# A change to a kernel

A Trainium2 kernel in raw Bass. Each change is traced through the code before it is run; then its result is given, and at the end why.

## The inputs

From the reference program:

~~~python
kernel_name = 'mk_cond_seq_d1_seqx_r2_a43de0'
~~~

The reference program's inputs, by name, type and shape:

~~~text
x: float32 [16, 512, 512]
cond_1024: float32 [16, 512]
mask_BxSxSx11_ik0: int32 [16, 512, 512, 11]
L0_cond_W_self: float32 [512, 1024]
L0_cond_b_self: float32 [512]
L0_cond_w_bias: float32 [11]
L0_cond_b_bias: float32 []
L0_cond_Wq: float32 [2, 512, 512]
L0_cond_bq: float32 [2, 512]
L0_cond_Wk: float32 [2, 512, 512]
L0_cond_bk: float32 [2, 512]
L0_cond_Wout: float32 [2, 16, 32, 512]
L0_cond_bout: float32 [2, 512]
~~~

## The kernel

This version passes the check below. Parts that the changes do not touch are left out, as marked.

~~~python
from contextlib import ExitStack
import concourse.bass as bass
import numpy as np
from concourse import mybir
F32 = mybir.dt.float32
F32R = mybir.dt.float32r
I32 = mybir.dt.int32
ALU = mybir.AluOpType
ACT = mybir.ActivationFunctionType
AX_X = mybir.AxisListType.X
P = 128
F = 512
FC = F // P
N = 512
T = N // P
M = 20
L = 11
H = 16
DH = F // H
D = 2
H4 = P // DH
HG = H // H4
GD = HG * D
BLK = H4 * M
S = GD * BLK
SH = S // 2
QG = HG * H4
MA = 16
MR = M - MA
WC = HG + 1
XL = 2
FL = 1
G2 = HG // 2
GU = FC * G2
LG = 3
VD = H4 + HG
NEG = -9000000000000000.0
SCALE = 1.0 / np.sqrt(DH)
def build(nc, B, a, out):
    KV = B * M
    VB_ROWS = (P // M) * M
    v_chunks = [(r, min(VB_ROWS, KV - r)) for r in range(0, KV, VB_ROWS)]
    with ExitStack() as ctx:
        def sb(name, shape, dt=F32, stack=ctx):
            return stack.enter_context(nc.sbuf_tensor(name, shape, dt))
        def sem(name):
            return ctx.enter_context(nc.semaphore(name))
        gen = ctx.enter_context(nc.psum_tensor("gen", [P, 2, 512], F32))
        aff = ctx.enter_context(nc.psum_tensor("aff", [P, 2, 2, 512], F32))
        tp = ctx.enter_context(nc.psum_tensor("tp", [P, 2, 512], F32))
# ... lines 51 to 53 left out
        wb = sb("wb", [P, L + 1])
# ... lines 55 to 62 left out
        xn = sb("xn", [P, 2, F])
        rsum, nzc = sb("rsum", [P, T]), sb("nzc", [P, T])
        bd = sb("bd", [P, GD, 2, H4, M])
        msk = sb("msk", [P, T, D, M, L], I32)
        prod = sb("prod", [P, T, D * M, L])
        bx = sb("bx", [P, T, D, M])
        neg = sb("neg", [P, T, D, M])
        cb = sb("cb", [P, S])
        khc = sb("khc", [P, 2, GD, M])
        mx = sb("mx", [P, T, D * QG])
        ssum = sb("ssum", [P, T, D * QG])
        rcp = sb("rcp", [P, T, D * QG])
        xh, xl = sb("xh", [P, FC, N], F32R), sb("xl", [P, FC, N], F32R)
        def slots(*held):
            made = {}
            for k in range(max(len(h) for h in held)):
                with ExitStack() as own:
                    for n, h in enumerate(held):
                        name, shape, dt = h[min(k, len(h) - 1)]
                        made.setdefault(name, sb(name if k < len(h) else f"{name}_held{k}", shape, dt, own))
            return made
# ... lines 84 to 119 left out
        kh_dram = nc.dram_tensor("kh_scratch", (P, B * GD * M), F32, kind="Internal").ap()
        c_dram = nc.dram_tensor("c_scratch", (B, S), F32, kind="Internal").ap()
        va_dram = nc.dram_tensor("va_scratch", (B, H4 * D, MA, HG * 2 * DH), F32, kind="Internal").ap()
        vr_dram = nc.dram_tensor("vr_scratch", (B, MR * H4 * D, HG, 2 * DH), F32, kind="Internal").ap()
        nz_dram = nc.dram_tensor("nz_scratch", (B, N), F32, kind="Internal").ap()
        s_small, s_q_in, s_w1, s_w2, s_kvx = sem("small_in"), sem("q_in"), sem("w1_in"), sem("w2_in"), sem("kvx_in")
        s_wk, s_wo, s_wq, s_id = sem("wk_in"), sem("wo_in"), sem("wq_in"), sem("ident_in")
        s_zero, s_w1h, s_w1l, s_kvh, s_kvl = sem("zeroed"), sem("w1_high"), sem("w1_low"), sem("kvx_high"), sem("kvx_low")
        s_wkh, s_wkl, s_woh, s_wol = sem("wk_high"), sem("wk_low"), sem("wo_high"), sem("wo_low")
        s_onesr, s_q, s_qb = sem("ones_set"), sem("q_ready"), sem("qb_done")
        s_kvs, s_kvnz, s_kvq = sem("kv_sums"), sem("kv_nonzero"), sem("kv_query")
        s_sfk, s_sfkf, s_sfkh, s_sfkl = sem("kv_feat"), sem("kv_feat_full"), sem("kv_feat_high"), sem("kv_feat_low")
        s_kp, s_k, s_cp, s_c4 = sem("k_ready"), sem("k_done"), sem("bqk_ready"), sem("bqk_done")
# ... lines 133 to 135 left out
        s_xin = sem("x_in")
        s_out = [sem("out_stored0"), sem("out_stored1")]
        s_mskin, s_khin, s_cin, s_vin = sem("mask_in"), sem("kh_in"), sem("bqk_in"), sem("v_in")
        s_xn0, s_xnin, s_rsum, s_nzc, s_nzst, s_nzin = (sem("rows0_in"), sem("rows_in"), sem("row_sums"), sem("nonzero_rows"), sem("nonzero_stored"),
                                                 sem("nonzero_in"))
        s_xh, s_xl = sem("x_high_done"), sem("x_low_done")
        s_sf, s_sfq, s_sfh, s_sfl, s_sfl2 = (sem("sf_ready"), sem("sf_query_added"), sem("sf_high_done"), sem("sf_low_done"),
                                              sem("sf_low_done2"))
# ... lines 144 to 146 left out
        s_sub, s_exp, s_sum, s_rcp, s_wr, s_w = (sem("shifted"), sem("exp_done"), sem("sum_done"),
                                           sem("recip_done"), sem("rest_weights_done"), sem("weights_done"))
        s_tp, s_wth, s_wtl = sem("transposed"), sem("wt_high_done"), sem("wt_low_done")
        s_vz, s_vr, s_pv, s_u, s_relu, s_ya, s_y = (sem("v_zeroed"), sem("v_rest_done"), sem("attn_ready"), sem("sum_sf_done"),
                                        sem("relu_done"), sem("x_added"), sem("out_done"))
        s_prod, s_vred, s_cond, s_neg, s_mk, s_bx = (sem("label_prod"), sem("label_sum"), sem("cond_done"),
                                                     sem("neg_done"), sem("label_bias_done"), sem("bias_done"))
        block = ctx.enter_context(nc.Block())
        SMALL = 9
        U0 = HG
        KEYS = ((1, 3), (1, 3), (1, 3), (0, 1))
        def g_part(g, u):
            f, k = u // G2, u % G2
            return g[:, f].rearrange("p b (g e) -> p g b e", g=HG)[:, 2 * k:2 * k + 2]
        def g_bank(u):
            return aff[:, u % G2, :, 0:SH].rearrange("p g (b e) -> p g b e", b=2)
        def pv_bank(j):
            return aff[:, j // 2, j % 2, :]
        def chunk(b, c):
            return b * WC + c
        def batches(eng, body):
            if B > 2:
                with eng.Fori(0, B // 2 - 1) as i:
                    for par in range(2):
                        body(i * 2 + par, par, i, 2)
            body(B - 2, 0, B // 2 - 1, 1)
            body(B - 1, 1, B // 2 - 1, 0)
        @block.sync
        def _(sp):
            def load_x(b):
                sp.dma_start(x[:].rearrange("p c n -> p (c n)"), a["x"][bass.ds(b, 1)].rearrange("o p c n -> p (o c n)")).then_inc(s_xin, 16)
            def load_rows(b, half):
                sp.dma_start(xn[:], a["xn"][bass.ds(b, 1), :, 2 * half:2 * half + 2].rearrange("o p t f -> p (o t) f")).then_inc(s_xnin, 16)
            def store_nonzero(b):
                sp.wait_ge(s_nzc, b + 1)
                sp.dma_start(nz_dram[bass.ds(b, 1)].rearrange("o (p t) -> p (o t)", p=P), nzc[:]).then_inc(s_nzst, 16)
            def load_nonzero(b):
                sp.wait_ge(s_nzst, b * 16 + 16)
                sp.dma_start(nz[:], nz_dram[bass.ds(b, 1)].to_broadcast([P, N])).then_inc(s_nzin, 16)
            def load_mask(b):
                sp.dma_start(msk[:].rearrange("p t d m l -> p t (d m l)"),
                             a["mask"][bass.ds(b, 1)].rearrange("o t p e -> p (o t) e")).then_inc(s_mskin, 16)
            def load_k(pair):
                sp.dma_start(khc[:].rearrange("p b g m -> p (b g m)"),
                             kh_dram[:, bass.ds(pair * (2 * GD * M), 2 * GD * M)]).then_inc(s_khin, 16)
            def load_c(b):
                sp.dma_start(cb[:], c_dram[bass.ds(b, 1)].to_broadcast([P, S])).then_inc(s_cin, 16)
            def load_v(b):
                own = va_dram[bass.ds(b, 1)].rearrange("o (h d) m (k e) -> h (o d m) k e", h=H4, e=DH)
                for h in range(H4):
                    r = h * D * MA
                    sp.dma_start(va[r:r + D * MA, :, :, h].rearrange("p g t e -> p (g t) e").bitcast(F32), own[h]).then_inc(s_vin, 16)
                for j in range(HG):
                    r = j * H4 * D * MR
                    sp.dma_start(vrc[r:r + H4 * D * MR].rearrange("p t e -> p (t e)"),
                                 vr_dram[bass.ds(b, 1), :, j].rearrange("o q e -> (o q) e")).then_inc(s_vin, 16)
# ... lines 203 to 212 left out
            sp.dma_start(wq[:], a["wq"]).then_inc(s_wq, 16)
            sp.dma_start(xn0, a["xn"][0]).then_inc(s_xn0, 16)
            sp.dma_start(woT[:], a["woT"]).then_inc(s_wo, 16)
            load_x(0)
            load_rows(1, 0)
            load_mask(0)
            store_nonzero(0)
            sp.wait_ge(s_bqp, GD)
            load_nonzero(0)
# ... lines 222 to 229 left out
            sp.wait_ge(s_c4, 1)
            sp.dma_start(c_dram.rearrange("b (g m) -> g b m", g=D * QG), c4[:]).then_inc(s_cst, 16)
            sp.wait_ge(s_cst, 16)
            load_c(0)
            sp.wait_ge(s_rsum, 3)
            load_rows(1, 1)
            for c, (r, nr) in enumerate(v_chunks):
                sp.wait_ge(s_vlo, D * (c + 1))
                for i in range(nr // M):
                    sp.dma_start(va_dram[r // M + i].rearrange("q m e -> m q e"),
                                 vsb[i * M:i * M + MA].rearrange("p h d g t e -> p (h d) (g t e)")).then_inc(s_vst, 16)
                    sp.dma_start(vr_dram[r // M + i].rearrange("(m q) g e -> m q (g e)", m=MR),
                                 vsb[i * M + MA:i * M + M].rearrange("p h d g t e -> p (h d) (g t e)")).then_inc(s_vst, 16)
            sp.wait_ge(s_mk, 1)
            load_mask(1)
            sp.wait_ge(s_xl, FC)
            load_x(1)
            sp.wait_ge(s_vst, 32 * B)
            sp.wait_ge(s_vz, 1)
            load_v(0)
            store_nonzero(1)
            sp.wait_ge(s_sfq, FC)
            load_nonzero(1)
            def batch(b, slot, i, ahead):
                if ahead == 2 and slot == 0:
                    sp.wait_ge(s_bd, i + 1)
                    load_k(i + 1)
                if ahead == 2:
                    sp.wait_ge(s_rsum, b * 2 + 4)
                    load_rows(b + 2, 0)
                if ahead >= 1:
                    sp.wait_ge(s_bx, b * T + T)
                    load_c(b + 1)
                if ahead == 2:
                    sp.wait_ge(s_xl, b * FC + 2 * FC)
                    load_x(b + 2)
                    sp.wait_ge(s_rsum, b * 2 + 5)
                    load_rows(b + 2, 1)
                    sp.wait_ge(s_mk, b + 2)
                    load_mask(b + 2)
                    store_nonzero(b + 2)
                    sp.wait_ge(s_sfq, b * FC + 2 * FC)
                    load_nonzero(b + 2)
                if ahead >= 1:
                    sp.wait_ge(s_pv, b * HG + HG)
                    load_v(b + 1)
                    sp.wait_ge(s_ya, b * 16 + 16)
                    sp.dma_start(out[bass.ds(b, 1)].rearrange("o p c n -> p (o c n)"),
                                 sff[slot][:].rearrange("p c n -> p (c n)")).then_inc(s_out[slot], 16)
                else:
                    for j in range(HG):
                        sp.wait_ge(s_y, j + 1)
                        sp.dma_start(out[b, :, j], sff[slot][:, j, :]).then_inc(s_out[slot], 16)
                    sp.wait_ge(s_out[0], (B // 2) * 16 + 16)
                    sp.wait_ge(s_out[1], (B // 2 - 1) * 16 + HG * 16 + 16)
            batches(sp, batch)
        @block.tensor
        def _(pe):
            def query():
                pe.wait_ge(s_q_in, 16)
                pe.wait_ge(s_w2, 16)
                for f in range(FC):
                    for c in range(FC):
                        mm = nc.tensor.matmul(gen[:, 0, f * B:(f + 1) * B], w2T[:, c, f * P:(f + 1) * P], qT[:, c, :],
                                              start=(c == 0), stop=(c == FC - 1))
                mm.then_inc(s_q, 1)
# ... lines 296 to 322 left out
            def bias_products():
                pe.wait_ge(s_k, GD)
                pe.wait_ge(s_bqd, 1)
                for g in range(GD):
                    mm = nc.tensor.matmul(aff[0:D * QG, 0, 0, 0:KV].rearrange("h (b m) -> h b m", m=M), bqd[:, g, :], kh[:, :, g, :],
                                          start=(g == 0), stop=(g == GD - 1))
                mm.then_inc(s_cp, 1)
            def values(c, d):
                r, nr = v_chunks[c]
                n = c * D + d
                if n >= 2:
                    pe.wait_ge(s_vlo, n - 1)
                for f in range(FC):
                    if n == 0:
                        pe.wait_ge(s_wol, f + 1)
                    mm = parts(tp[0:nr, d, :], (sfkvh[:, f, r:r + nr], sfkvl[:, f, r:r + nr]), (woh[:, f, d, :], wol[:, f, d, :]),
                               f == 0, f == FC - 1)
                mm.then_inc(s_vp, 1)
            def parts(acc, lhs, rhs, first, last):
                (lh, ll), (rh, rl) = lhs, rhs
                nc.tensor.matmul(acc, lh, rh, start=first, stop=False)
                nc.tensor.matmul(acc, lh, rl, start=False, stop=False)
                return nc.tensor.matmul(acc, ll, rh, start=False, stop=last)
# ... lines 346 to 368 left out
                                              wq[:, hg, d, f * P:(f + 1) * P], bd[:, hg * D + d], start=True, stop=True)
                mm.then_inc(s_g, 1)
            def scores(b, slot, pair):
                pe.wait_ge(s_sfl, b * FL + FL)
                pe.wait_ge(s_sfl2, b * (FC - FL) + (FC - FL))
                pe.wait_ge(s_gl, pair * GU + GU)
                for t in range(T):
                    if t < 2:
                        pe.wait_ge(s_u, b * HG + (2 * t + 2))
                    else:
                        pe.wait_ge(s_z, b * T + (t - 1))
                    for f in range(FC):
                        sh, sl = sfh[:, f, t * P:(t + 1) * P], sfl[:, f, t * P:(t + 1) * P]
                        for i, (s, g) in enumerate(((sh, gh), (sh, gl), (sl, gh))):
                            for half in range(2):
                                mm = nc.tensor.matmul(aff[:, t % 2, half, 0:SH], s, g[:, f, slot, half * SH:(half + 1) * SH],
                                                      start=(f == 0 and i == 0), stop=(f == FC - 1 and i == 2))
                    mm.then_inc(s_aff, 1)
            def transposes(b, slot, c):
                if c >= 2:
                    pe.wait_ge(s_wtl, chunk(b, c - 1))
                for t in range(T):
                    if c == 0:
                        pe.wait_ge(s_w, b * T + (t + 1))
                    mm = nc.tensor.transpose(tp[:, chunk(slot, c) % 2, t * P:(t + 1) * P], zr[:, t, :] if c == 0 else z[slot][:, t, (c - 1) * P:c * P],
                                             ident[:])
                mm.then_inc(s_tp, 1)
            def attend_rest(b, slot, pair):
                pe.wait_ge(s_vr, b + 1)
                pe.wait_ge(s_wtl, chunk(b, 1))
                pe.wait_ge(s_z, b * T + T)
                if slot == 1 and pair is not None:
                    pe.wait_ge(s_gl, pair * GU + GU)
                for k, (t, w) in enumerate(((0, wth), (0, wtl), (1, wth))):
                    for j in range(HG):
                        r = slice(j * H4 * D * MR, (j + 1) * H4 * D * MR)
                        nc.tensor.matmul(pv_bank(j), vr[r, t].rearrange("p h e -> p (h e)"), w[r, 0, :], start=(k == 0), stop=False)
            def attend(b, j):
                pe.wait_ge(s_wtl, chunk(b, j + 2))
                mm = parts(pv_bank(j), tuple(va[:, j, t].rearrange("p h e -> p (h e)") for t in range(2)), (wth[:, j + 1, :], wtl[:, j + 1, :]), False, True)
                mm.then_inc(s_pv, 1)
# ... lines 410 to 431 left out
            def batch(b, slot, i, ahead):
                n = b + 1
                pair = i + 1 if ahead >= 1 and slot == 1 else None
                scores(b, slot, i)
                if ahead >= 1:
                    for f in range(FC - 1):
                        self_feat(n, f, pair)
                transposes(b, slot, 0)
                transposes(b, slot, 1)
                if ahead >= 1:
                    self_feat(n, FC - 1, pair)
                transposes(b, slot, 2)
                attend_rest(b, slot, pair)
                transposes(b, slot, 3)
                attend(b, 0)
                transposes(b, slot, 4)
                for j in range(1, HG):
                    attend(b, j)
            batches(pe, batch)
        @block.scalar
        def _(act):
            def x_high(n):
                act.wait_ge(s_xin, n * 16 + 16)
                for c in range(FC):
                    nc.scalar.activation(xh[:, c, :], x[:, c, :], ACT.Copy).then_inc(s_xh, 1)
            def labels(n, some):
                for l in some:
                    last = nc.scalar.activation(prod[:, :, :, l], msk[:, :, :, :, l].rearrange("p t d m -> p t (d m)"), ACT.Copy, scale=wb[:, l:l + 1])
                last.then_inc(s_prod, 1)
            def sf_high(n, slot, f):
                act.wait_ge(s_sfq, n * FC + (f + 1))
                nc.scalar.activation(sfh[:, f, :], sff[slot][:, f, :], ACT.Copy).then_inc(s_sfh, 1)
            def k_blocks(pair):
                act.wait_ge(s_khin, pair * 16 + 16)
                for h in range(H4):
                    r = slice(h * DH, (h + 1) * DH)
                    last = nc.scalar.activation(bd[r, :, :, h, :], khc[r].rearrange("p b g m -> p g b m"), ACT.Copy)
                last.then_inc(s_bd, 1)
            def evict_g(pair, u):
                act.wait_ge(s_g, pair * GU + (u + 1))
                nc.scalar.activation(g_part(gh, u), g_bank(u), ACT.Copy).then_inc(s_gh, 1)
            def evict_wt(b, slot, c):
                act.wait_ge(s_tp, chunk(b, c + 1))
                nc.scalar.activation(wth[:, c, :], tp[:, chunk(slot, c) % 2, :], ACT.Copy).then_inc(s_wth, 1)
            def relu(b, slot, j):
                act.wait_ge(s_u, U0 + b * HG + (j + 1))
                nc.scalar.activation(sff[slot][:, j, :], sff[slot][:, j, :], ACT.Relu, bias=bosum[:, j:j + 1]).then_inc(s_relu, 1)
            def value_high(c, d):
                r, nr = v_chunks[c]
                act.wait_ge(s_vp, c * D + d + 1)
                if c == 0 and d == 0:
                    act.wait_ge(s_rsum, 2)
                if c > 0 and d == 0:
                    act.wait_ge(s_vst, 32 * (r // M))
                for g in range(HG):
                    hi = nc.scalar.activation(vsb[0:nr, :, d, g, 0, :].bitcast(F32R),
                                              tp[0:nr, d, g * P:(g + 1) * P].rearrange("p (h e) -> p h e", h=H4), ACT.Copy)
                hi.then_inc(s_vhi, 1)
# ... lines 490 to 507 left out
            act.wait_ge(s_cp, 1)
            nc.scalar.activation(c4[:].rearrange("h b m -> h (b m)"), aff[0:D * QG, 0, 0, 0:KV], ACT.Copy).then_inc(s_c4, 1)
            value_high(0, 0)
            value_high(0, 1)
            act.wait_ge(s_zero, 1)
            k_blocks(0)
            act.wait_ge(s_mskin, 16)
            act.wait_ge(s_bqp, GD)
            for g in range(LG):
                labels(0, range(g, L, LG))
            act.wait_ge(s_bo, 2)
            sf_high(0, 0, 0)
            sf_high(0, 0, 1)
            value_high(1, 0)
# ... lines 522 to 527 left out
            evict_g(0, 3)
            value_high(2, 1)
            evict_g(0, 4)
            sf_high(0, 0, 3)
            for u in range(5, GU):
                evict_g(0, u)
            def batch(b, slot, i, ahead):
                n, other = b + 1, 1 - slot
                next_g = ahead >= 1 and slot == 1
                if next_g:
                    k_blocks(i + 1)
                if ahead >= 1:
                    act.wait_ge(s_sf, b * FC + FC)
                    x_high(n)
                    act.wait_ge(s_mskin, n * 16 + 16)
                    act.wait_ge(s_vred, b * D + D)
                    labels(n, range(0, L, LG))
                for t in range(T):
                    act.wait_ge(s_sub, b * T + (t + 1))
                    nc.scalar.activation(z[slot][:, t, :], z[slot][:, t, :], ACT.Exp).then_inc(s_exp, 1)
                    if ahead >= 1 and t + 1 < LG:
                        labels(n, range(t + 1, L, LG))
                for f in range(FC - 1):
                    if next_g:
                        evict_g(i + 1, 2 * f)
                    if ahead >= 1:
                        sf_high(n, other, f)
                    if next_g:
                        evict_g(i + 1, 2 * f + 1)
                evict_wt(b, slot, 0)
                evict_wt(b, slot, 1)
                if next_g:
                    evict_g(i + 1, GU - 2)
                    evict_g(i + 1, GU - 1)
                if ahead >= 1:
                    sf_high(n, other, FC - 1)
                for c in range(2, WC):
                    evict_wt(b, slot, c)
                for j in range(HG):
                    relu(b, slot, j)
            batches(act, batch)
        @block.vector
        def _(dve):
            def row_sums(n, half, src, s_in, count):
                dve.wait_ge(s_in, count)
                nc.vector.tensor_reduce(rsum[:, 2 * half:2 * half + 2], src, AX_X, ALU.add).then_inc(s_rsum, 1)
            def nonzero(n, stored):
                dve.wait_ge(s_rsum, n * 2 + 2)
                if stored:
                    dve.wait_ge(s_nzst, n * 16)
                nc.vector.tensor_scalar(nzc[:], rsum[:], 0.0, None, ALU.not_equal).then_inc(s_nzc, 1)
            def add_query(n, slot, f):
                if f == 0:
                    dve.wait_ge(s_nzin, n * 16 + 16)
                dve.wait_ge(s_sf, n * FC + (f + 1))
                nc.vector.scalar_tensor_tensor(sff[slot][:, f, :], nz[:], qb[:, f, bass.ds(n, 1)], gen[:, f % 2, :],
                                               ALU.mult, ALU.add).then_inc(s_sfq, 1)
            def sf_low(n, slot):
                dve.wait_ge(s_sfh, n * FC + FC)
                nc.vector.tensor_tensor(sfl[:, FC - 1, :], sff[slot][:, FC - 1, :], sfh[:, FC - 1, :].bitcast(F32),
                                        ALU.subtract).then_inc(s_sfl, 1)
            def g_low(pair, u):
                dve.wait_ge(s_gh, pair * GU + (u + 1))
                nc.vector.tensor_tensor(g_part(gl, u), g_bank(u), g_part(gh, u).bitcast(F32), ALU.subtract).then_inc(s_gl, 1)
            def wt_low(b, slot, c):
                dve.wait_ge(s_wth, chunk(b, c + 1))
                nc.vector.tensor_tensor(wtl[:, c, :], tp[:, chunk(slot, c) % 2, :], wth[:, c, :].bitcast(F32),
                                        ALU.subtract).then_inc(s_wtl, 1)
            def add_sf(b, slot, j):
                dve.wait_ge(s_pv, b * HG + (j + 1))
                nc.vector.tensor_tensor(sff[slot][:, j, :], pv_bank(j), sff[slot][:, j, :], ALU.add).then_inc(s_u, 1)
            def label_sum(n, d):
                if d == 0:
                    dve.wait_ge(s_prod, n * LG + LG)
                nc.vector.tensor_reduce(bx[:, :, d, :], prod[:, :, d * M:(d + 1) * M], AX_X, ALU.add).then_inc(s_vred, 1)
            def label_mask(n):
                dve.wait_ge(s_mskin, n * 16 + 16)
                nc.vector.tensor_reduce(neg[:], msk[:], AX_X, ALU.add).then_inc(s_cond, 1)
                dve.wait_ge(s_cond, n + 1)
                nc.vector.tensor_scalar(neg[:], neg[:], 0.0, NEG, ALU.is_le, ALU.mult).then_inc(s_neg, 1)
            def label_bias(n):
                dve.wait_ge(s_vred, n * D + D)
                dve.wait_ge(s_neg, n + 1)
                nc.vector.scalar_tensor_tensor(bx[:], bx[:], wb[:, L:L + 1], neg[:], ALU.add, ALU.add).then_inc(s_mk, 1)
            def shift(b, slot, t):
                dve.wait_ge(s_aff, b * T + (t + 1))
                dve.wait_ge(s_bx, b * T + (t + 1))
                zt = z[slot][:, t, :].rearrange("p (s e) -> p s e", s=2)
                nc.vector.tensor_tensor(zt, aff[:, t % 2, :, 0:SH], zt, ALU.add).then_inc(s_z, 1)
                dve.wait_ge(s_z, b * T + (t + 1))
                nc.vector.tensor_reduce(mx[:, t, :], z[slot][:, t, :].rearrange("p (g m) -> p g m", m=M), AX_X, ALU.max).then_inc(s_mx, 1)
            def total(b, slot, t):
                dve.wait_ge(s_exp, b * T + (t + 1))
                nc.vector.tensor_reduce(ssum[:, t, :], z[slot][:, t, :].rearrange("p (g m) -> p g m", m=M), AX_X, ALU.add).then_inc(s_sum, 1)
                dve.wait_ge(s_sum, b * T + (t + 1))
                nc.vector.reciprocal(rcp[:, t, :], ssum[:, t, :]).then_inc(s_rcp, 1)
            def value_low(c, d):
                r, nr = v_chunks[c]
                dve.wait_ge(s_vhi, c * D + d + 1)
                for g in range(HG):
                    lo = nc.vector.tensor_tensor(vsb[0:nr, :, d, g, 1, :].bitcast(F32R),
                                                 tp[0:nr, d, g * P:(g + 1) * P].rearrange("p (h e) -> p h e", h=H4),
                                                 vsb[0:nr, :, d, g, 0, :], ALU.subtract)
                lo.then_inc(s_vlo, 1)
            def key(g):
                dve.wait_ge(s_kp, g + 1)
                nc.vector.tensor_scalar(kh[:, :, g, :], gen[:, g % 2, 0:KV].rearrange("p (b m) -> p b m", m=M), bkc[:, g:g + 1], float(SCALE),
                                        ALU.add, ALU.mult).then_inc(s_k, 1)
            def query_bias(g):
                if g >= 3:
                    dve.wait_ge(s_bqp, g - 2)
                nc.vector.tensor_tensor_reduce(prod[:].rearrange("p t m l -> p (t m l)")[:, (g % 3) * F:(g % 3 + 1) * F],
                                               wq[:, g // D, g % D, :], nz[:], 1.0, bqc[:, g:g + 1],
                                               ALU.mult, ALU.add, bqp[:, g:g + 1]).then_inc(s_bqp, 1)
            nc.vector.memset(ones_r[:].bitcast(F32), 1.0).then_inc(s_onesr, 1)
            nc.vector.memset(bd[:], 0.0).then_inc(s_zero, 1)
            for c in range(FC):
                dve.wait_ge(s_w1h, c + 1)
                nc.vector.tensor_tensor(w1l[:, c], w1raw[:, c], w1h[:, c].bitcast(F32), ALU.subtract).then_inc(s_w1l, 1)
            for c in range(FC):
                dve.wait_ge(s_kvh, c + 1)
                nc.vector.tensor_tensor(kvl[:, c], kvx[:, c], kvh[:, c].bitcast(F32), ALU.subtract).then_inc(s_kvl, 1)
            dve.wait_ge(s_q, 1)
            dve.wait_ge(s_kvs, 1)
            nc.vector.tensor_copy(qb[:].rearrange("p c b -> p (c b)"), gen[:, 0, 0:FC * B]).then_inc(s_qb, 1)
            nc.vector.tensor_scalar(kvnz[:].rearrange("p b m -> p (b m)"), gen[:, 1, 0:KV], 0.0, None, ALU.not_equal).then_inc(s_kvnz, 1)
            dve.wait_ge(s_qb, 1)
# ... lines 655 to 697 left out
            value_low(1, 1)
            g_low(0, 1)
            label_sum(0, 0)
            add_query(0, 0, 2)
            g_low(0, 2)
            label_sum(0, 1)
            label_bias(0)
            value_low(2, 0)
            g_low(0, 3)
            value_low(2, 1)
# ... lines 708 to 712 left out
            nonzero(1, True)
            g_low(0, 6)
            g_low(0, 7)
            dve.wait_ge(s_bo, 2)
            nc.vector.memset(rcp[:, 0, 0:1], 0.0).then_inc(s_u, U0)
            def batch(b, slot, i, ahead):
                n, other = b + 1, 1 - slot
                next_g = ahead >= 1 and slot == 1
                if ahead >= 1:
                    label_mask(n)
                shift(b, slot, 0)
                shift(b, slot, 1)
                total(b, slot, 0)
                shift(b, slot, 2)
                total(b, slot, 1)
                shift(b, slot, 3)
                total(b, slot, 2)
                if next_g:
                    g_low(i + 1, 0)
                if ahead >= 1:
                    dve.wait_ge(s_out[other], (i + slot) * 16 + 16)
                    add_query(n, other, 0)
                total(b, slot, 3)
                if next_g:
                    g_low(i + 1, 1)
                    g_low(i + 1, 2)
                if ahead == 2:
                    row_sums(b + 2, 0, xn[:], s_xnin, b * 32 + 48)
                if ahead >= 1:
                    add_query(n, other, 1)
                    label_sum(n, 0)
                if next_g:
                    g_low(i + 1, 3)
                    g_low(i + 1, 4)
                if ahead >= 1:
                    label_sum(n, 1)
                    label_bias(n)
                    add_query(n, other, 2)
                if next_g:
                    g_low(i + 1, 5)
                wt_low(b, slot, 0)
                wt_low(b, slot, 1)
                if next_g:
                    g_low(i + 1, 6)
                if ahead == 2:
                    row_sums(b + 2, 1, xn[:], s_xnin, b * 32 + 64)
                if next_g:
                    g_low(i + 1, 7)
                if ahead == 2:
                    nonzero(b + 2, True)
                if ahead >= 1:
                    add_query(n, other, FC - 1)
                wt_low(b, slot, 2)
                if ahead >= 1:
                    sf_low(n, other)
                wt_low(b, slot, 3)
                add_sf(b, slot, 0)
                wt_low(b, slot, 4)
                for j in range(1, HG):
                    add_sf(b, slot, j)
            batches(dve, batch)
        @block.gpsimd
        def _(pool):
            def x_low(n, c):
                pool.wait_ge(s_xh, n * FC + (c + 1))
                nc.gpsimd.tensor_tensor(xl[:, c, :], x[:, c, :], xh[:, c, :].bitcast(F32), ALU.subtract).then_inc(s_xl, 1)
            def sf_low(n, slot, f):
                pool.wait_ge(s_sfh, n * FC + (f + 1))
                nc.gpsimd.tensor_tensor(sfl[:, f, :], sff[slot][:, f, :], sfh[:, f, :].bitcast(F32), ALU.subtract).then_inc(s_sfl2, 1)
            def bias(n, slot, t):
                nc.gpsimd.tensor_tensor(
                    z[slot][:, t, :].rearrange("p (q e) -> p q e", q=QG), cb[:].rearrange("p (q e) -> p q e", q=QG),
                    bx[:, t].rearrange("p d m -> p (d m)").unsqueeze(1).to_broadcast([P, QG, D * M]), ALU.add).then_inc(s_bx, 1)
            def heads(v, t, m):
                return v[:, t, :].unsqueeze(2).to_broadcast([P, D * QG, m])
            def zt(slot, t):
                return z[slot][:, t, :].rearrange("p (g m) -> p g m", m=M)
            def sub_max(b, slot, t):
                pool.wait_ge(s_mx, b * T + (t + 1))
                nc.gpsimd.tensor_tensor(zt(slot, t), zt(slot, t), heads(mx, t, M), ALU.subtract).then_inc(s_sub, 1)
            def normalise_rest(b, slot, t):
                pool.wait_ge(s_rcp, b * T + (t + 1))
                nc.gpsimd.tensor_tensor(zr[:, t, :].rearrange("p (j m q) -> p j q m", j=HG, m=MR),
                                        z[slot][:, t, :].rearrange("p (j q m) -> p j q m", j=HG, m=M)[:, :, :, MA:],
                                        rcp[:, t, :].rearrange("p (j q) -> p j q", j=HG).unsqueeze(3).to_broadcast([P, HG, H4 * D, MR]),
                                        ALU.mult).then_inc(s_wr, 1)
            def normalise(b, slot, t):
                pool.wait_ge(s_wr, b * T + (t + 1))
                nc.gpsimd.tensor_tensor(z[slot][:, t, 0:HG * P].rearrange("p (g m) -> p g m", m=MA), zt(slot, t)[:, :, 0:MA],
                                        heads(rcp, t, MA), ALU.mult).then_inc(s_w, 1)
            def value_rest(b):
                pool.wait_ge(s_vin, b * (16 * VD) + 16 * VD)
                nc.gpsimd.tensor_tensor(vr[:], vrc[:].unsqueeze(2).to_broadcast([P, 2, H4, DH]),
                                        pmask[:].unsqueeze(1).unsqueeze(3).to_broadcast([P, 2, H4, DH]), ALU.mult).then_inc(s_vr, 1)
            def add_x(b, slot):
                pool.wait_ge(s_relu, b * HG + HG)
                nc.gpsimd.dma_start(sff[slot][:].rearrange("p c n -> p (c n)"), a["x"][bass.ds(b, 1)].rearrange("o p c n -> p (o c n)"),
                                    accum_op=ALU.add).then_inc(s_ya, 16)
            for c in range(FC):
                x_low(0, c)
            pool.wait_ge(s_k, GD)
            pool.wait_ge(s_bo, 2)
            nc.gpsimd.memset(va[:].bitcast(F32), 0.0).then_inc(s_vz, 1)
            sf_low(0, 0, 0)
            sf_low(0, 0, 1)
            pool.wait_ge(s_mk, 1)
            pool.wait_ge(s_cin, 16)
            pool.wait_ge(s_vp, D * len(v_chunks))
            bias(0, 0, 0)
            bias(0, 0, 1)
# ... lines 823 to 825 left out
            def batch(b, slot, i, ahead):
                n, other = b + 1, 1 - slot
                if ahead >= 1:
                    x_low(n, 0)
                    x_low(n, 1)
                sub_max(b, slot, 0)
                if ahead >= 1:
                    x_low(n, 2)
                sub_max(b, slot, 1)
                normalise_rest(b, slot, 0)
                if ahead >= 1:
                    x_low(n, 3)
                normalise(b, slot, 0)
                sub_max(b, slot, 2)
                normalise_rest(b, slot, 1)
                value_rest(b)
                normalise(b, slot, 1)
                sub_max(b, slot, 3)
                for t in range(2, T):
                    normalise_rest(b, slot, t)
                    normalise(b, slot, t)
                if ahead >= 1:
                    for f in range(FC - FL):
                        sf_low(n, other, f)
                    pool.wait_ge(s_mk, n + 1)
                    pool.wait_ge(s_cin, n * 16 + 16)
                    for t in range(T):
                        bias(n, other, t)
                    add_x(b, slot)
                else:
                    for j in range(HG):
                        pool.wait_ge(s_relu, b * HG + (j + 1))
                        nc.gpsimd.tensor_tensor(sff[slot][:, j, :], sff[slot][:, j, :], x[:, j, :], ALU.add).then_inc(s_y, 1)
            batches(pool, batch)
def kernel(x, cond_1024, mask_BxSxSx11_ik0, L0_cond_W_self, L0_cond_b_self, L0_cond_w_bias, L0_cond_b_bias,
# ... lines 861 to 864 left out
    B = x.shape[0]
# ... lines 866 to 869 left out
    def chunked(wT):
        return np.ascontiguousarray(wT.reshape(FC, P, *wT.shape[1:]).swapaxes(0, 1))
    ins = {}
    ins["x"] = np.ascontiguousarray(x.reshape(B, N, FC, P).transpose(0, 3, 2, 1))
    ins["xn"] = np.ascontiguousarray(x.reshape(B, P, T, F))
    edges = np.stack([adj[:, :, :M, :], adj[:, :M].transpose(0, 2, 1, 3)], axis=2)
    ins["mask"] = np.ascontiguousarray(edges.reshape(B, T, P, D * M * L))
    ins["w1T"] = chunked(Ws[:, :F].T)
    ins["w2T"] = chunked(Ws[:, F:].T)
    ins["wq"] = np.ascontiguousarray(Wq.reshape(D, HG, P, F).transpose(2, 1, 0, 3))
# ... lines 880 to 894 left out
    ins["pmask"] = np.tile(np.repeat(np.eye(H4, dtype=f32), D, axis=0), (HG * MR, 1))
    nc = bacc.Bacc("TRN2", target_bir_lowering=False, num_devices=1)
    aps = {}
    for name, v in ins.items():
        aps[name] = nc.dram_tensor(f"in_{name}", v.shape, mybir.dt.from_np(v.dtype), kind="ExternalInput").ap()
    out = nc.dram_tensor("out_y", (B, P, FC, N), F32, kind="ExternalOutput").ap()
# ... lines 901 to 905 left out
~~~

## The check

Each version is built for the chip and then run in the instruction-level simulator with its race detector on. The run must end, and the outputs must be finite and agree with the reference within bounds. A version can fail by a data race, a semaphore race, a deadlock, NaN or inf, wrong values, a read of memory that it has not written, or a refusal by the build. The simulator fills memory that was never written with NaN and refuses most reads of bytes that still belong to an earlier tile. The race detector takes semaphore waits and drains, with what follows from them, as order. Queue order serves between TensorE's matmuls and transposes, except in the row-tile case below; on another engine it does not order a compute instruction's write after an earlier compute instruction's read, whatever the distance. It also counts as data races, when nothing orders them, two engines on one PSUM bank and 32-partition quadrant, reads included; two matmuls from different row tiles of one tiling mode into one bank and quadrant; and two Pool instructions in which different Q7 cores both read or both write the same 16 partitions, the cores being counted from each operand's start partition. A wait on an engine's compute instruction covers its earlier compute instructions. Most reads of SBUF or PSUM bytes last written under another tensor's name are refused, padding included.

## Change 1, to the kernel above

~~~diff
--- before.py
+++ after.py
@@ -64,13 +64,13 @@
         rsum, nzc = sb("rsum", [P, T]), sb("nzc", [P, T])
         bd = sb("bd", [P, GD, 2, H4, M])
         msk = sb("msk", [P, T, D, M, L], I32)
-        prod = sb("prod", [P, T, D * M, L])
+        prod = sb("prod", [P, T, D * M, L + 1])
         bx = sb("bx", [P, T, D, M])
-        neg = sb("neg", [P, T, D, M])
+        cond = sb("cond", [P, T, D * M])
+        one = sb("one", [P, T])
         cb = sb("cb", [P, S])
         khc = sb("khc", [P, 2, GD, M])
         mx = sb("mx", [P, T, D * QG])
-        ssum = sb("ssum", [P, T, D * QG])
         rcp = sb("rcp", [P, T, D * QG])
         xh, xl = sb("xh", [P, FC, N], F32R), sb("xl", [P, FC, N], F32R)
         def slots(*held):
@@ -126,7 +126,7 @@
         s_wk, s_wo, s_wq, s_id = sem("wk_in"), sem("wo_in"), sem("wq_in"), sem("ident_in")
         s_zero, s_w1h, s_w1l, s_kvh, s_kvl = sem("zeroed"), sem("w1_high"), sem("w1_low"), sem("kvx_high"), sem("kvx_low")
         s_wkh, s_wkl, s_woh, s_wol = sem("wk_high"), sem("wk_low"), sem("wo_high"), sem("wo_low")
-        s_onesr, s_q, s_qb = sem("ones_set"), sem("q_ready"), sem("qb_done")
+        s_onesr, s_one, s_q, s_qb = sem("ones_set"), sem("one_set"), sem("q_ready"), sem("qb_done")
         s_kvs, s_kvnz, s_kvq = sem("kv_sums"), sem("kv_nonzero"), sem("kv_query")
         s_sfk, s_sfkf, s_sfkh, s_sfkl = sem("kv_feat"), sem("kv_feat_full"), sem("kv_feat_high"), sem("kv_feat_low")
         s_kp, s_k, s_cp, s_c4 = sem("k_ready"), sem("k_done"), sem("bqk_ready"), sem("bqk_done")
@@ -149,8 +149,8 @@
         s_tp, s_wth, s_wtl = sem("transposed"), sem("wt_high_done"), sem("wt_low_done")
         s_vz, s_vr, s_pv, s_u, s_relu, s_ya, s_y = (sem("v_zeroed"), sem("v_rest_done"), sem("attn_ready"), sem("sum_sf_done"),
                                         sem("relu_done"), sem("x_added"), sem("out_done"))
-        s_prod, s_vred, s_cond, s_neg, s_mk, s_bx = (sem("label_prod"), sem("label_sum"), sem("cond_done"),
-                                                     sem("neg_done"), sem("label_bias_done"), sem("bias_done"))
+        s_prod, s_vred, s_cond, s_neg, s_bx = (sem("label_prod"), sem("label_sum"), sem("cond_done"),
+                                                     sem("edge_terms_done"), sem("bias_done"))
         block = ctx.enter_context(nc.Block())
         SMALL = 9
         U0 = HG
@@ -214,8 +214,8 @@
             sp.dma_start(xn0, a["xn"][0]).then_inc(s_xn0, 16)
             sp.dma_start(woT[:], a["woT"]).then_inc(s_wo, 16)
             load_x(0)
+            load_mask(0)
             load_rows(1, 0)
-            load_mask(0)
             store_nonzero(0)
             sp.wait_ge(s_bqp, GD)
             load_nonzero(0)
@@ -233,6 +233,8 @@
             load_c(0)
             sp.wait_ge(s_rsum, 3)
             load_rows(1, 1)
+            sp.wait_ge(s_neg, 3)
+            load_mask(1)
             for c, (r, nr) in enumerate(v_chunks):
                 sp.wait_ge(s_vlo, D * (c + 1))
                 for i in range(nr // M):
@@ -240,34 +242,34 @@
                                  vsb[i * M:i * M + MA].rearrange("p h d g t e -> p (h d) (g t e)")).then_inc(s_vst, 16)
                     sp.dma_start(vr_dram[r // M + i].rearrange("(m q) g e -> m q (g e)", m=MR),
                                  vsb[i * M + MA:i * M + M].rearrange("p h d g t e -> p (h d) (g t e)")).then_inc(s_vst, 16)
-            sp.wait_ge(s_mk, 1)
-            load_mask(1)
             sp.wait_ge(s_xl, FC)
             load_x(1)
             sp.wait_ge(s_vst, 32 * B)
             sp.wait_ge(s_vz, 1)
             load_v(0)
             store_nonzero(1)
+            load_rows(2, 0)
             sp.wait_ge(s_sfq, FC)
             load_nonzero(1)
+            sp.wait_ge(s_neg, 6)
+            load_mask(2)
             def batch(b, slot, i, ahead):
                 if ahead == 2 and slot == 0:
                     sp.wait_ge(s_bd, i + 1)
                     load_k(i + 1)
                 if ahead == 2:
-                    sp.wait_ge(s_rsum, b * 2 + 4)
-                    load_rows(b + 2, 0)
-                if ahead >= 1:
-                    sp.wait_ge(s_bx, b * T + T)
+                    sp.wait_ge(s_rsum, b * 2 + 5)
+                    load_rows(b + 2, 1)
+                if ahead == 2:
+                    sp.wait_ge(s_xl, b * FC + 2 * FC)
+                if ahead >= 1:
                     load_c(b + 1)
                 if ahead == 2:
-                    sp.wait_ge(s_xl, b * FC + 2 * FC)
                     load_x(b + 2)
-                    sp.wait_ge(s_rsum, b * 2 + 5)
-                    load_rows(b + 2, 1)
-                    sp.wait_ge(s_mk, b + 2)
-                    load_mask(b + 2)
+                    sp.wait_ge(s_neg, b * 3 + 9)
+                    load_mask(b + 3)
                     store_nonzero(b + 2)
+                    load_rows(b + 3, 0)
                     sp.wait_ge(s_sfq, b * FC + 2 * FC)
                     load_nonzero(b + 2)
                 if ahead >= 1:
@@ -369,8 +371,6 @@
                                               wq[:, hg, d, f * P:(f + 1) * P], bd[:, hg * D + d], start=True, stop=True)
                 mm.then_inc(s_g, 1)
             def scores(b, slot, pair):
-                pe.wait_ge(s_sfl, b * FL + FL)
-                pe.wait_ge(s_sfl2, b * (FC - FL) + (FC - FL))
                 pe.wait_ge(s_gl, pair * GU + GU)
                 for t in range(T):
                     if t < 2:
@@ -378,6 +378,10 @@
                     else:
                         pe.wait_ge(s_z, b * T + (t - 1))
                     for f in range(FC):
+                        if t == 0 and f < FC - FL:
+                            pe.wait_ge(s_sfl2, b * (FC - FL) + (f + 1))
+                        elif t == 0:
+                            pe.wait_ge(s_sfl, b * FL + FL)
                         sh, sl = sfh[:, f, t * P:(t + 1) * P], sfl[:, f, t * P:(t + 1) * P]
                         for i, (s, g) in enumerate(((sh, gh), (sh, gl), (sl, gh))):
                             for half in range(2):
@@ -454,6 +458,13 @@
                 act.wait_ge(s_xin, n * 16 + 16)
                 for c in range(FC):
                     nc.scalar.activation(xh[:, c, :], x[:, c, :], ACT.Copy).then_inc(s_xh, 1)
+            def edge_terms(n):
+                act.wait_ge(s_cond, n + 1)
+                nc.scalar.activation(cond[:], cond[:], ACT.Relu).then_inc(s_neg, 1)
+                act.wait_ge(s_neg, n * 3 + 1)
+                nc.scalar.activation(cond[:], cond[:], ACT.Relu, scale=-1.0, bias=one[:, 0:1]).then_inc(s_neg, 1)
+                act.wait_ge(s_neg, n * 3 + 2)
+                nc.scalar.activation(prod[:, :, :, L], cond[:], ACT.Identity, scale=NEG, bias=wb[:, L:L + 1]).then_inc(s_neg, 1)
             def labels(n, some):
                 for l in some:
                     last = nc.scalar.activation(prod[:, :, :, l], msk[:, :, :, :, l].rearrange("p t d m -> p t (d m)"), ACT.Copy, scale=wb[:, l:l + 1])
@@ -515,6 +526,7 @@
             act.wait_ge(s_bqp, GD)
             for g in range(LG):
                 labels(0, range(g, L, LG))
+            edge_terms(0)
             act.wait_ge(s_bo, 2)
             sf_high(0, 0, 0)
             sf_high(0, 0, 1)
@@ -528,9 +540,15 @@
             evict_g(0, 3)
             value_high(2, 1)
             evict_g(0, 4)
+            act.wait_ge(s_mskin, 32)
+            act.wait_ge(s_vred, D)
+            labels(1, range(0, L, LG))
+            labels(1, range(1, L, LG))
             sf_high(0, 0, 3)
             for u in range(5, GU):
                 evict_g(0, u)
+            labels(1, range(2, L, LG))
+            edge_terms(1)
             def batch(b, slot, i, ahead):
                 n, other = b + 1, 1 - slot
                 next_g = ahead >= 1 and slot == 1
@@ -539,14 +557,17 @@
                 if ahead >= 1:
                     act.wait_ge(s_sf, b * FC + FC)
                     x_high(n)
-                    act.wait_ge(s_mskin, n * 16 + 16)
-                    act.wait_ge(s_vred, b * D + D)
-                    labels(n, range(0, L, LG))
+                if ahead == 2:
+                    act.wait_ge(s_mskin, b * 16 + 48)
+                    act.wait_ge(s_vred, b * D + 2 * D)
+                    labels(b + 2, range(0, L, LG))
                 for t in range(T):
                     act.wait_ge(s_sub, b * T + (t + 1))
                     nc.scalar.activation(z[slot][:, t, :], z[slot][:, t, :], ACT.Exp).then_inc(s_exp, 1)
-                    if ahead >= 1 and t + 1 < LG:
-                        labels(n, range(t + 1, L, LG))
+                    if ahead == 2 and t + 1 < LG:
+                        labels(b + 2, range(t + 1, L, LG))
+                    if ahead == 2 and t + 1 == LG:
+                        edge_terms(b + 2)
                 for f in range(FC - 1):
                     if next_g:
                         evict_g(i + 1, 2 * f)
@@ -575,7 +596,7 @@
                 dve.wait_ge(s_rsum, n * 2 + 2)
                 if stored:
                     dve.wait_ge(s_nzst, n * 16)
-                nc.vector.tensor_scalar(nzc[:], rsum[:], 0.0, None, ALU.not_equal).then_inc(s_nzc, 1)
+                nc.vector.scalar_tensor_tensor(nzc[:], rsum[:], 0.0, one[:], ALU.not_equal, ALU.mult).then_inc(s_nzc, 1)
             def add_query(n, slot, f):
                 if f == 0:
                     dve.wait_ge(s_nzin, n * 16 + 16)
@@ -599,16 +620,11 @@
             def label_sum(n, d):
                 if d == 0:
                     dve.wait_ge(s_prod, n * LG + LG)
+                    dve.wait_ge(s_neg, n * 3 + 3)
                 nc.vector.tensor_reduce(bx[:, :, d, :], prod[:, :, d * M:(d + 1) * M], AX_X, ALU.add).then_inc(s_vred, 1)
             def label_mask(n):
                 dve.wait_ge(s_mskin, n * 16 + 16)
-                nc.vector.tensor_reduce(neg[:], msk[:], AX_X, ALU.add).then_inc(s_cond, 1)
-                dve.wait_ge(s_cond, n + 1)
-                nc.vector.tensor_scalar(neg[:], neg[:], 0.0, NEG, ALU.is_le, ALU.mult).then_inc(s_neg, 1)
-            def label_bias(n):
-                dve.wait_ge(s_vred, n * D + D)
-                dve.wait_ge(s_neg, n + 1)
-                nc.vector.scalar_tensor_tensor(bx[:], bx[:], wb[:, L:L + 1], neg[:], ALU.add, ALU.add).then_inc(s_mk, 1)
+                nc.vector.tensor_reduce(cond[:].rearrange("p t (d m) -> p t d m", d=D), msk[:], AX_X, ALU.add).then_inc(s_cond, 1)
             def shift(b, slot, t):
                 dve.wait_ge(s_aff, b * T + (t + 1))
                 dve.wait_ge(s_bx, b * T + (t + 1))
@@ -618,9 +634,9 @@
                 nc.vector.tensor_reduce(mx[:, t, :], z[slot][:, t, :].rearrange("p (g m) -> p g m", m=M), AX_X, ALU.max).then_inc(s_mx, 1)
             def total(b, slot, t):
                 dve.wait_ge(s_exp, b * T + (t + 1))
-                nc.vector.tensor_reduce(ssum[:, t, :], z[slot][:, t, :].rearrange("p (g m) -> p g m", m=M), AX_X, ALU.add).then_inc(s_sum, 1)
+                nc.vector.tensor_reduce(rcp[:, t, :], z[slot][:, t, :].rearrange("p (g m) -> p g m", m=M), AX_X, ALU.add).then_inc(s_sum, 1)
                 dve.wait_ge(s_sum, b * T + (t + 1))
-                nc.vector.reciprocal(rcp[:, t, :], ssum[:, t, :]).then_inc(s_rcp, 1)
+                nc.vector.reciprocal(rcp[:, t, :], rcp[:, t, :]).then_inc(s_rcp, 1)
             def value_low(c, d):
                 r, nr = v_chunks[c]
                 dve.wait_ge(s_vhi, c * D + d + 1)
@@ -640,6 +656,7 @@
                                                wq[:, g // D, g % D, :], nz[:], 1.0, bqc[:, g:g + 1],
                                                ALU.mult, ALU.add, bqp[:, g:g + 1]).then_inc(s_bqp, 1)
             nc.vector.memset(ones_r[:].bitcast(F32), 1.0).then_inc(s_onesr, 1)
+            nc.vector.memset(one[:], 1.0).then_inc(s_one, 1)
             nc.vector.memset(bd[:], 0.0).then_inc(s_zero, 1)
             for c in range(FC):
                 dve.wait_ge(s_w1h, c + 1)
@@ -698,10 +715,9 @@
             value_low(1, 1)
             g_low(0, 1)
             label_sum(0, 0)
+            label_sum(0, 1)
             add_query(0, 0, 2)
             g_low(0, 2)
-            label_sum(0, 1)
-            label_bias(0)
             value_low(2, 0)
             g_low(0, 3)
             value_low(2, 1)
@@ -713,14 +729,21 @@
             nonzero(1, True)
             g_low(0, 6)
             g_low(0, 7)
+            label_mask(1)
             dve.wait_ge(s_bo, 2)
             nc.vector.memset(rcp[:, 0, 0:1], 0.0).then_inc(s_u, U0)
             def batch(b, slot, i, ahead):
                 n, other = b + 1, 1 - slot
                 next_g = ahead >= 1 and slot == 1
                 if ahead >= 1:
-                    label_mask(n)
+                    dve.wait_ge(s_bx, b * T + T)
+                    label_sum(n, 0)
+                    label_sum(n, 1)
+                if ahead == 2:
+                    row_sums(b + 2, 0, xn[:], s_xnin, b * 32 + 48)
                 shift(b, slot, 0)
+                if ahead == 2:
+                    label_mask(b + 2)
                 shift(b, slot, 1)
                 total(b, slot, 0)
                 shift(b, slot, 2)
@@ -729,24 +752,24 @@
                 total(b, slot, 2)
                 if next_g:
                     g_low(i + 1, 0)
+                    total(b, slot, 3)
+                if ahead == 2:
+                    row_sums(b + 2, 1, xn[:], s_xnin, b * 32 + 64)
+                    nonzero(b + 2, True)
                 if ahead >= 1:
                     dve.wait_ge(s_out[other], (i + slot) * 16 + 16)
                     add_query(n, other, 0)
-                total(b, slot, 3)
                 if next_g:
                     g_low(i + 1, 1)
                     g_low(i + 1, 2)
-                if ahead == 2:
-                    row_sums(b + 2, 0, xn[:], s_xnin, b * 32 + 48)
+                else:
+                    total(b, slot, 3)
                 if ahead >= 1:
                     add_query(n, other, 1)
-                    label_sum(n, 0)
                 if next_g:
                     g_low(i + 1, 3)
                     g_low(i + 1, 4)
                 if ahead >= 1:
-                    label_sum(n, 1)
-                    label_bias(n)
                     add_query(n, other, 2)
                 if next_g:
                     g_low(i + 1, 5)
@@ -754,21 +777,17 @@
                 wt_low(b, slot, 1)
                 if next_g:
                     g_low(i + 1, 6)
-                if ahead == 2:
-                    row_sums(b + 2, 1, xn[:], s_xnin, b * 32 + 64)
-                if next_g:
                     g_low(i + 1, 7)
-                if ahead == 2:
-                    nonzero(b + 2, True)
                 if ahead >= 1:
                     add_query(n, other, FC - 1)
                 wt_low(b, slot, 2)
-                if ahead >= 1:
-                    sf_low(n, other)
                 wt_low(b, slot, 3)
                 add_sf(b, slot, 0)
                 wt_low(b, slot, 4)
-                for j in range(1, HG):
+                add_sf(b, slot, 1)
+                if ahead >= 1:
+                    sf_low(n, other)
+                for j in range(2, HG):
                     add_sf(b, slot, j)
             batches(dve, batch)
         @block.gpsimd
@@ -815,7 +834,7 @@
             nc.gpsimd.memset(va[:].bitcast(F32), 0.0).then_inc(s_vz, 1)
             sf_low(0, 0, 0)
             sf_low(0, 0, 1)
-            pool.wait_ge(s_mk, 1)
+            pool.wait_ge(s_vred, D)
             pool.wait_ge(s_cin, 16)
             pool.wait_ge(s_vp, D * len(v_chunks))
             bias(0, 0, 0)
@@ -847,7 +866,7 @@
                 if ahead >= 1:
                     for f in range(FC - FL):
                         sf_low(n, other, f)
-                    pool.wait_ge(s_mk, n + 1)
+                    pool.wait_ge(s_vred, n * D + D)
                     pool.wait_ge(s_cin, n * 16 + 16)
                     for t in range(T):
                         bias(n, other, t)
@@ -871,9 +890,9 @@
         return np.ascontiguousarray(wT.reshape(FC, P, *wT.shape[1:]).swapaxes(0, 1))
     ins = {}
     ins["x"] = np.ascontiguousarray(x.reshape(B, N, FC, P).transpose(0, 3, 2, 1))
-    ins["xn"] = np.ascontiguousarray(x.reshape(B, P, T, F))
+    ins["xn"] = np.ascontiguousarray(np.concatenate([x, x[-1:]]).reshape(B + 1, P, T, F))
     edges = np.stack([adj[:, :, :M, :], adj[:, :M].transpose(0, 2, 1, 3)], axis=2)
-    ins["mask"] = np.ascontiguousarray(edges.reshape(B, T, P, D * M * L))
+    ins["mask"] = np.concatenate([edges, edges[-1:]]).reshape(B + 1, T, P, D * M * L)
     ins["w1T"] = chunked(Ws[:, :F].T)
     ins["w2T"] = chunked(Ws[:, F:].T)
     ins["wq"] = np.ascontiguousarray(Wq.reshape(D, HG, P, F).transpose(2, 1, 0, 3))
~~~

### Trace

1. The diff, in order.
 - Buffers: `prod` gets L+1 = 12 columns; `neg` becomes `cond`; `one` [P,4] is new; `ssum` goes.
 - Semaphores: `s_one` is new and `s_mk` goes; `s_neg` now counts 3 per batch.
 - SP preamble: `load_mask(0)` and `load_mask(1)` come earlier; `load_rows(2, 0)` and `load_mask(2)` are new.
 - SP batch: rows and masks are loaded one step further ahead; `load_c` loses its `s_bx` wait.
 - PE: `scores` waits on `s_sfl2`/`s_sfl` per f at t=0.
 - ACT: `edge_terms` is new; `labels` run for b+2; labels and edge terms of 1 are in the preamble.
 - DVE: `nonzero` takes `one`; `label_sum` waits `s_neg`; `label_bias` goes; `total` works in place in `rcp`; the batch is reordered.
 - Pool: it waits `s_vred`. Host: `xn` and `mask` get B+1 entries.

2. Space. `prod` grows by 4·40·4 = 640 B, `one` by 16 B, `ssum` frees 4·32·4 = 512 B, and `cond` equals `neg`. The net is +144 B, so no sum is needed. `query_bias` slices the flat `prod` to 1536 of 1920 elements, which is in bounds.

3. Values of `edge_terms`. Relu(cond), then Relu(1 − cond), gives 1 for a zero count and 0 for an integer count of 1 or more. Identity then gives NEG or 0, plus `wb[:, L]`. The 12-column reduce yields the old sum up to rounding. Scale and bias are an immediate and a [P,1] pointer, which the Trainium skill's ScalarE page allows. All 12 columns are written before the reduce, because `s_prod` and `s_neg >= n*3+3` are both awaited.

4. `one`: nobody printed waits on `s_one`. ACT reads it after `s_cond >= n+1`, a DVE instruction later than the memset. DVE itself waits `s_qb >= 1`, also later than the memset, before the left-out lines. Both readers are covered.

5. `cond` and `prod` reuse.
 - `label_mask(1)` follows `label_sum(0,0)`, which waited `s_neg >= 3`, so the readers of `cond` are done.
 - In batch 0, `label_mask(2)` follows `label_sum(1,0)` with `s_neg >= 6`. At b=B-3, `label_mask(B-1)` follows `s_neg >= (B-2)*3+3`.
 - ACT `labels(b + 2)` waits `s_vred >= b*D+2D`, meaning both sums of b+1. `labels(1)` waits `s_vred >= 2`. Write-after-read is closed.

6. Masks. SP loads 0, 1 (after `s_neg` 3) and 2 (after 6), then b+3 after `b*3+9`. At b=0, 9 means `edge_terms(2)` is done; it follows `label_mask(2)` through `s_cond` and all ACT labels of 2. The last index is B-3+3 = B, valid in a B+1 array. The `s_mskin` waits for b+2 have passed before load b+3, so two loads never mix counts.

7. Rows. Loads are (1,0)=16, (1,1)=32, (2,0)=48; DVE waits 48 and 64 at b=0. SP loads (2,1) after `s_rsum >= 5`, and sums 1–4 belong to batches 0 and 1. `load_rows(b + 3, 0)` follows `store_nonzero(b + 2)`, whose `s_nzc` follows both sums. The last trip reads row B, which exists. Closed.

8. Deadlock. DVE batch b needs `s_bx >= b*T+4`. `bias(b)` runs in Pool batch b-1 and needs `s_vred` from the start of DVE batch b-1; no circle. SP's `s_neg` wait needs exp t=2 of batch b; of SP's loads, DVE before that waits only for masks and rows loaded a batch earlier. With `next_g`, `g_low(…,0)` precedes `total(3)` as before, and `total(3)` runs once on each branch. In the preamble, ACT `edge_terms(0)` needs `label_mask(0)`, whose DVE place is left out; no guess is made. `edge_terms(1)` needs `label_mask(1)`, after `g_low(0, 7)`, whose eviction precedes it on ACT.

9. `scores`: Pool's `s_sfl2` for f implies `sfh[f]`, and `s_sfl` covers f=3. By the end of t=0 all old waits were made, before `self_feat`. The `aff` banks are still guarded by `s_u`, `s_z` and `s_gl`.

10. `total` in place: the reduce into `rcp[:, t]` follows `s_exp`, hence `s_sub` of Pool, which covers `normalise(b-1, …)` earlier on Pool. The reciprocal waits `s_sum`. The memset of `rcp[:,0,0:1]` precedes the `s_mx` reduce on which that chain rests. `sf_low` after `add_sf(b, 1)` holds up nothing PE needs, since PE wants `s_sfl` only at the next scores.

11. `load_c(b + 1)` overwrites `cb`, which `bias(b, …)` reads on Pool in batch b-1. With ahead == 2, SP waits `s_xl >= b*FC+2*FC`, the last `x_low(b+1)`, later on Pool than `bias(b)`. At b=0 that is 8, after `bias(0)`. Covered.

12. With ahead == 1, b = B-2, does anything stand before `load_c(B-1)`? The `s_xl` wait is under `if ahead == 2`, and the `s_bx` wait was removed. SP's last waits are those of batch B-3: `s_rsum`; `s_xl` for `x_low(B-2)`, which precedes `bias(B-2)` on Pool; `s_neg` for edge terms B-1; `s_nzc`; `s_sfq`; `s_nzst`; `s_pv` of B-3; and `s_ya` of B-3. The waits on `s_bx >= (B-2)*T+…` are by DVE in batch B-2, and SP has observed nothing from that batch.

13. Does `s_ya` cover it? `add_x(B-3)` is issued after the four `bias(B-2)`, but its increments come from the DMA. Before it Pool waits only `s_relu`, which leads through `add_sf` and `s_pv` and never to the `s_bx` of `bias(B-2)`. The Trainium skill's GPSIMD page says a Pool instruction does not hold the next one back until all cores finish, so starting the DMA does not show that the bias reads ended. A wait on an engine's compute instruction covers its earlier compute instructions, but this wait is on a DMA. The read of `cb` and its overwrite by `load_c(B-1)` are then unordered, though far apart in time.

14. Weighing. The masks, rows, edge terms and in-place sum close by named waits. The open place is the next-to-last batch's `load_c`, ordered only by the issue of `add_x` on Pool. A detector that takes only waits as order is expected to report it as a data race on `cb`. The remaining doubt is whether completion of a Pool-issued DMA is credited with Pool's earlier instructions.

Verdict before the run: it fails with a data race (chance of passing: 42 in 100).

### Result

The version failed with a data race.

~~~text
RaceCondition: Single-core race (core 0)
WRITE(cb) without proper synchronization with prior op READ(cb) which is Pool instruction #366, but this WRITE is only synchronized with Pool instructions through #359. The current op is SDMA packets on HWDGE queue of SP (qSPDynamicHW) engines 0,1,2,3,4,5,6,7,8,9,10,11,12,13,14,15 (#305 on engine 0).
Prior Instruction I-3084 :  PL TensorTensor out=[dt.float32@z0_set+1920:[[2560, 128], [1, 640]]] in=[dt.float32@cb_set:[[640, 128], [1, 640]], dt.float32@bx_set+120:[[160, 128], [0, 16], [1, 40]]] op=AluOpType.add  update:S[bias_done]++1
Current Instruction I-379 :  SP DMACopy out=[dt.float32@cb_set:[[640, 128], [1, 640]]] in=[dt.float32@c_scratch_set+9600:[[0, 128], [1, 640]]] queue=qSPDynamicHW mode=Copy oob_is_err=True cce_op=AluOpType.bypass single_packet=False ant_dge_precooked=True  update:S[bqk_in]+=16
~~~

## Trying a fix

Steps 12 and 13 found it. `c_scratch_set+9600` is 15·640, so the WRITE is `load_c(15)` at `b` = 14. `z0_set+1920` and `bx_set+120` make the READ `bias(14, 0, 3)`, Pool #366; order reaches only #359. The removed `s_bx` wait must return for `ahead == 1`.

~~~diff
--- before.py
+++ after.py
@@ -263,4 +263,6 @@
                 if ahead == 2:
                     sp.wait_ge(s_xl, b * FC + 2 * FC)
+                elif ahead == 1:
+                    sp.wait_ge(s_bx, b * T + T)
                 if ahead >= 1:
                     load_c(b + 1)
~~~

At `b` = 14 the wait asks `s_bx` for 60, the count after `bias(14, 0, 3)`, so all reads of `cb` precede `load_c(15)`. Those biases run in Pool batch 13 and need only `load_c(14)` and label sums already under way, so no circle arises. Batches with `ahead == 2` keep their `s_xl` cover. No buffer or count changes. The remaining risk is a second race in the last two batches, hidden by this one. Chance of passing: 88 in 100.

The patched version passed the check.

The run confirms that the `s_bx` wait at `ahead == 1` closes the race and that no second one shows; nothing was run on a chip. It cures the fault. The wait at every `ahead >= 1` would also do. The forecast's "need only" is false: in Pool batch 13 `sf_low`, with its `s_sfh` waits, comes before the biases.

## Why change 1 failed

`cb` is read by Pool and overwritten by a DMA from SP, so the load must come after a wait that follows the readers. Before the change, `s_bx` gave this at every `ahead >= 1`.

That a DMA's completion does not cover Pool's earlier reads that Pool had neither waited for nor drained comes from the message: SP had the wait on `s_ya`, and it did not count. The GPSIMD page says one Pool instruction does not hold back the next. Harm on a chip is unclear and not run.

The trace in hindsight. Steps 12 and 13 decided it, and their conclusion holds. Recounted, step 11's 8 at b=0, step 7's 48 and 64, and step 2's +144 B all hold. But step 2's "so no sum is needed" does not follow: the net grows, and only the build, which accepted the kernel, shows that it fits. Step 1 is too broad on the rows: only half 0 is loaded one batch further ahead, as `load_rows(b + 3, 0)`, while half 1 is still loaded for `b + 2`.

Step 14 left open whether a Pool-issued DMA's completion is credited with Pool's earlier instructions. The message settles it for the detector: it is not, for instructions that Pool had neither waited for nor drained before it issued the DMA.

Step 8 left the DVE place of `label_mask(0)` open because those lines are left out. The patched version keeps the same mask, row and edge-term scheme and passed, so no deadlock arose there in the simulator.

To carry over. When a reader's own wait is removed because another wait seems to cover it, check the covering wait on the last trips too, where a guard such as `ahead == 2` drops it. Do not count the completion of a DMA issued from Pool as proof that Pool's earlier compute reads are finished, unless Pool had waited for those reads, or made an explicit drain after them, before it issued the DMA.
